# A change to a kernel

A Trainium2 kernel in raw Bass. Each change is traced through the code before it is run; then its result is given, and at the end why.

## The inputs

From the reference program:

~~~python
kernel_name = 'mk_rec_standalone_d1_rec_r8_55eb64'
_drawn_inputs = setup_inputs
def setup_inputs(seed: int=0):
    np.random.seed(seed)
    _w = jnp.asarray
    def _rec_inputs():
        import jax
        import jax.numpy as jnp
        _rk = jax.random.key(seed)
        r_x = -0.000849101 + 1.0004 * jax.random.normal(jax.random.fold_in(_rk, 1), (512, 39, 16), jnp.float32)
        return r_x
    r_x = _rec_inputs()
    def _L0_rec_setup():
        import jax, jax.numpy as jnp
        import numpy as np
        LAYER_SIZES = [128, 128, 128]
        F0 = 39
        D = 16
        B = 256
        key = jax.random.key(seed)
        ks = jax.random.split(key, 4)
        field_nums = [F0, LAYER_SIZES[0] // 2, LAYER_SIZES[1] // 2]
        x = jax.random.normal(ks[0], (B, F0, D), dtype=jnp.float32)
        W0 = jax.random.normal(ks[1], (F0 * field_nums[0], LAYER_SIZES[0]), dtype=jnp.float32) * 0.05
        W1 = jax.random.normal(ks[2], (F0 * field_nums[1], LAYER_SIZES[1]), dtype=jnp.float32) * 0.05
        W2 = jax.random.normal(ks[3], (F0 * field_nums[2], LAYER_SIZES[2]), dtype=jnp.float32) * 0.05
        b0 = jnp.zeros((LAYER_SIZES[0],), jnp.float32)
        b1 = jnp.zeros((LAYER_SIZES[1],), jnp.float32)
        b2 = jnp.zeros((LAYER_SIZES[2],), jnp.float32)
        return {'x': x, 'W0': W0, 'W1': W1, 'W2': W2, 'b0': b0, 'b1': b1, 'b2': b2}
    _L0_rec_all = _L0_rec_setup()
    _L0_rec_in = {k: v for k, v in _L0_rec_all.items() if k in ('W0', 'W1', 'W2', 'b0', 'b1', 'b2')}
    del _L0_rec_all
    return {'r_x': r_x, 'L0_rec_W0': _L0_rec_in['W0'], 'L0_rec_W1': _L0_rec_in['W1'], 'L0_rec_W2': _L0_rec_in['W2'], 'L0_rec_b0': _L0_rec_in['b0'], 'L0_rec_b1': _L0_rec_in['b1'], 'L0_rec_b2': _L0_rec_in['b2']}
def setup_inputs(seed=0):
    import zlib
    import numpy as np
    out = dict(_drawn_inputs(seed))
    spreads = {'L0_rec_b0': (0.0, 0.308), 'L0_rec_b1': (0.0, 0.481), 'L0_rec_b2': (0.0, 0.486)}
    factors = {}
    for name, (base, spread) in spreads.items():
        noise = np.random.default_rng([zlib.crc32(name.encode()), seed]).standard_normal(out[name].shape)
        drawn = base * np.exp(spread * noise) if base else spread * noise
        out[name] = jnp.asarray(drawn.astype(out[name].dtype))
    for name, factor in factors.items():
        out[name] = (out[name] * factor).astype(out[name].dtype)
    return out
~~~

## The kernel

This version passes the check below.

~~~python
from contextlib import ExitStack
import concourse.bass as bass
from concourse import mybir
F32 = mybir.dt.float32
F32R = mybir.dt.float32r
ALU = mybir.AluOpType
ACT = mybir.ActivationFunctionType
AX_X = mybir.AxisListType.X
FIELDS = 39
DIM = 16
BATCH = 512
SIZE = 128
HALF = SIZE // 2
COLS = BATCH * DIM
N = 512
BLOCKS = COLS // N
PAIRS = BLOCKS // 2
BB = N // DIM
SHIFTS = FIELDS // 2 + 1
PER = 3
T0 = -(-SHIFTS // PER)
P0 = PER * FIELDS
P0_LAST = (SHIFTS - PER * (T0 - 1)) * FIELDS
T12 = -(-FIELDS // 2)
G = 2
TILES = (T0, T12, T12)
KINDS = ("WPWP", "PWPWPPVPPV", "PPWPVPPWPV")
G12 = len(KINDS[1])
SCHEDULE = "111112100122221001212222"
SCHEDULE_1 = "112222222111000011111222"
WHOLE_RING, RAW_RING, HI_RING, LO_RING = 4, 4, 6, 4
V_LAG = 2
XREP_AT = 5
RELU0_AT = 21
RELU1_AT = 0
RELU2_AT = 3
SUM1_AT = 7
SUM2_AT = 8
assert KINDS[1][-1] == KINDS[2][-1] == "V"
def steps(schedule):
    seen, full = [0, 0, 0], []
    for c in schedule:
        layer = int(c)
        full.append((layer, seen[layer], KINDS[layer][seen[layer]]))
        seen[layer] += 1
    assert seen == [len(k) for k in KINDS]
    return full
STEP = steps(SCHEDULE)
STEP_1 = steps(SCHEDULE_1)
def order(j):
    if isinstance(j, int):
        return [e for e in (STEP_1 if j == 1 else STEP) if 0 <= j + (1, 0, -1)[e[0]] < BLOCKS]
    return STEP
def before(kinds, j, pos):
    here = sum(e[2] in kinds for e in order(j)[:pos])
    if isinstance(j, int):
        return here + sum(e[2] in kinds for i in range(-1, j) for e in order(i))
    return before(kinds, 1, 0) + (j - 1) * sum(e[2] in kinds for e in STEP) + here
def tiles_of(layer, g):
    return range(G * g, min(G * g + G, TILES[layer]))
def rows_of(layer, t):
    if layer == 0:
        return P0 if t < T0 - 1 else P0_LAST
    return 128
def weight_places():
    place, n = {}, {"split": 0, "whole": 0}
    for layer, g, kind in sorted(STEP):
        for t in tiles_of(layer, g):
            if kind != "W":
                place[layer, t] = n["split"]
                n["split"] += 1
            elif layer:
                place[layer, t] = n["whole"]
                n["whole"] += 1
            else:
                place[layer, t] = t
    return place, n["split"], n["whole"]
PLACE, N_SPLIT, N_WHOLE = weight_places()
SPLIT_TILES = [[t for l, g, k in sorted(STEP) if l == layer and k != "W" for t in tiles_of(l, g)]
               for layer in range(3)]
SPLIT_FROM = [PLACE[layer, ts[0]] for layer, ts in enumerate(SPLIT_TILES)]
SPLIT_COUNT = [len(ts) for ts in SPLIT_TILES]
SPLIT0 = [(PLACE[0, tiles_of(0, g)[0]], tiles_of(0, g)) for g, k in enumerate(KINDS[0]) if k != "W"]
SPLIT2_BEFORE = (1, 6)
ASIDE = 6
assert len(SPLIT0) > 0 and SPLIT_COUNT[1] <= 16 and SPLIT_COUNT[2] <= 16
def cin(nc, x, x0, w0a, w0b, w1, w2, w_rest, b, out):
    with ExitStack() as ctx:
        def sb(name, shape, dt=F32):
            return ctx.enter_context(nc.sbuf_tensor(name, shape, dt))
        def psum(name, shape):
            return ctx.enter_context(nc.psum_tensor(name, shape, F32))
        def sem(name):
            return ctx.enter_context(nc.semaphore(name))
        w0 = sb("w0", [P0, T0, SIZE])
        w_whole = sb("w_whole", [128, N_WHOLE, SIZE])
        w_hi = sb("w_hi", [128, N_SPLIT, SIZE], F32R)
        w_lo = sb("w_lo", [128, N_SPLIT, SIZE], F32R)
        bias = sb("bias", [128, 3])
        xfirst = sb("xfirst", [128, 1 + T0, N])
        xshift = xfirst[0:P0, 1:1 + T0, :]
        xwide = sb("xwide", [128, 2, T12, N])
        z_whole = sb("z_whole", [128, WHOLE_RING, G, N])
        z_raw = sb("z_raw", [128, RAW_RING, G, N])
        z_hi = sb("z_hi", [128, HI_RING, G, N], F32R)
        z_lo = sb("z_lo", [128, LO_RING, G, N], F32R)
        direct = sb("direct", [128, 2, N])
        last = sb("last", [128, N])
        sums01 = sb("sums01", [128, BATCH])
        sums2 = sb("sums2", [128, BATCH])
        acc = [psum(f"acc{l}", [128, N]) for l in range(3)]
        h = [psum("h0", [128, N]), psum("h1", [128, N])]
        xrep_psum = psum("xrep_psum", [128, N])
        z_psum = psum("z_psum", [128, G, N])
        stage = [None, xwide[:, 1, T12 - 4:T12, :].rearrange("p a (b s) -> p (a b) s", s=SIZE),
                 xwide[:, 1, T12 - 8:T12 - 4, :].rearrange("p a (b s) -> p (a b) s", s=SIZE)]
        w0t = direct[:].rearrange("p a (b s) -> p (a b) s", s=SIZE)[0:P0, 0:T0, :]
        w0_in = sem("w0_in")
        w0_folded = sem("w0_folded")
        w_staged = [None, sem("w1_staged"), sem("w2_staged")]
        w_whole_in = sem("w_whole_in")
        w_hi_made = sem("w_hi_made")
        w_lo_made = sem("w_lo_made")
        w1_lo_made = sem("w1_lo_made")
        bias_in = sem("bias_in")
        xfirst_in = sem("xfirst_in")
        xfirst_head_in = sem("xfirst_head_in")
        xw_in = [[sem(f"xw_in{p}_{g}") for g in range(G12)] for p in range(2)]
        made = {k: sem(f"z_made_{k}") for k in "WPV"}
        hi_made = sem("hi_made")
        lo_made = {"P": sem("lo_made_P"), "V": sem("lo_made_V")}
        whole_used = sem("whole_used")
        split_used = sem("split_used")
        xrep_ready = sem("xrep_ready")
        h_ready = [sem("h0_ready"), sem("h1_ready")]
        acc_read = [sem(f"acc_read{l}") for l in range(3)]
        summed = sem("summed")
        out_sent = sem("out_sent")
        def step_of(pair, par):
            return 2 * pair + 1 + par
        def slot(kinds, pair, par, pos, ring):
            j = step_of(pair, par)
            return before(kinds, j if isinstance(j, int) else 3 + par, pos) % ring
        for kinds, ring in (("W", WHOLE_RING), ("P", RAW_RING), ("PV", HI_RING), ("PV", LO_RING)):
            assert 2 * sum(e[2] in kinds for e in STEP) % ring == 0
        def place_of(j, layer):
            return [e[:2] for e in order(j)].index((layer, len(KINDS[layer]) - 1))
        def made_all(j, layer):
            kind = KINDS[layer][-1]
            return made[kind], before(kind, j, place_of(j, layer)) + 1
        def ready(eng, semaphore, value):
            if not isinstance(value, int) or value > 0:
                eng.wait_ge(semaphore, value)
        def take(eng, z, hi, lo, layer, g):
            n = len(tiles_of(layer, g))
            rows = P0 if layer == 0 else 128
            if layer and g == G12 - 1:
                under = slice(HALF, 128)
                eng.tensor_tensor(lo[:, 0:n - 1, :], z[:, 0:n - 1, :], hi[:, 0:n - 1, :].bitcast(F32), ALU.subtract)
                return eng.tensor_tensor(hi[under, n - 1, :], z[under, n - 1, :], hi[under, n - 1, :].bitcast(F32),
                                         ALU.subtract)
            return eng.tensor_tensor(lo[0:rows, 0:n, :], z[0:rows, 0:n, :], hi[0:rows, 0:n, :].bitcast(F32),
                                     ALU.subtract)
        block = ctx.enter_context(nc.Block())
        @block.sync
        def _(sp):
            def load_first(j, landed, slots=range(1 + T0)):
                src = bass.AP(x0.tensor, x0.offset + 128 * (1 + T0) * N * j + N * slots[0],
                              [[(1 + T0) * N, 128], [1, len(slots) * N]])
                sp.dma_start(xfirst[:, slots[0]:slots[-1] + 1, :], src).then_inc(landed, 16)
            def load_wide(j, half, g):
                src = bass.AP(x.tensor, x.offset + 128 * T12 * N * j + 128 * G * N * g, [[G * N, 128], [1, G * N]])
                sp.dma_start(xwide[:, half, G * g:G * (g + 1), :], src).then_inc(xw_in[half][g], 16)
            def refill(pair, par):
                j = step_of(pair, par)
                for pos, (layer, g, kind) in enumerate(order(j)):
                    if layer == 0 and g == len(KINDS[0]) - 1 and not (isinstance(j, int) and j + 2 >= BLOCKS):
                        sp.wait_ge(*made_all(j, 0))
                        load_first(j + 2, xfirst_in)
                    if layer == 2 and not (isinstance(j, int) and j + 1 >= BLOCKS):
                        sp.wait_ge(made[kind], before(kind, j, pos) + 1)
                        load_wide(j + 1, par, g)
            sp.dma_start(w0[:], w0a).then_inc(w0_in, 16)
            sp.dma_start(w0t, w0b).then_inc(w0_in, 16)
            load_first(0, xfirst_head_in, range(0, 1 + 2 * G))
            load_first(0, xfirst_in, range(1 + 2 * G, 1 + T0))
            sp.dma_start(bias[:], b).then_inc(bias_in, 16)
            sp.dma_start(stage[1][:, 0:SPLIT_COUNT[1], :], w1).then_inc(w_staged[1], 16)
            for g in range(ASIDE):
                load_wide(0, 0, g)
                if g == 0:
                    sp.dma_start(w_whole[:], w_rest).then_inc(w_whole_in, 16)
            sp.wait_ge(*made_all(-1, 0))
            load_first(1, xfirst_in)
            sp.dma_start(stage[2][:, 0:SPLIT_COUNT[2], :], w2).then_inc(w_staged[2], 16)
            for g in range(ASIDE, G12):
                load_wide(0, 0, g)
            for g in range(ASIDE):
                load_wide(1, 1, g)
            sp.wait_ge(*made_all(0, 0))
            load_first(2, xfirst_in)
            sp.wait_ge(w1_lo_made, 1)
            sp.wait_ge(w_lo_made, len(SPLIT0) + 1)
            for g in range(ASIDE, G12):
                load_wide(1, 1, g)
            for par in range(2):
                refill(0, par)
            with sp.Fori(1, PAIRS - 2) as pair:
                for par in range(2):
                    refill(pair, par)
            for par in range(2):
                refill(PAIRS - 2, par)
            done = BATCH - BB
            sp.wait_ge(summed, 2 * BLOCKS - 1)
            sp.dma_start(out[0:HALF, :], sums01[HALF:SIZE, :]).then_inc(out_sent, 16)
            sp.dma_start(out[HALF:SIZE, :], sums01[0:HALF, :]).then_inc(out_sent, 16)
            sp.dma_start(out[SIZE:2 * SIZE, 0:done], sums2[:, 0:done]).then_inc(out_sent, 16)
            sp.wait_ge(summed, 2 * BLOCKS)
            sp.dma_start(out[SIZE:2 * SIZE, done:BATCH], sums2[:, done:BATCH]).then_inc(out_sent, 16)
            sp.wait_ge(out_sent, 64)
        @block.vector
        def _(dve):
            def products(pair, par, pos):
                j = step_of(pair, par)
                layer, g, kind = order(j)[pos]
                n = len(tiles_of(layer, g))
                rows = P0 if layer == 0 else 128
                if layer == 0:
                    first = isinstance(j, int) and j == -1
                    if g == 0:
                        dve.wait_ge(xrep_ready, j + 2)
                    if first and g == 0:
                        dve.wait_ge(xfirst_head_in, 16)
                    elif g == (2 if first else 0):
                        dve.wait_ge(xfirst_in, 16 * (j + 2))
                    in0 = xrep_psum[0:P0, None, :].to_broadcast([P0, n, N])
                    in1 = xshift[:, G * g:G * g + n, :]
                elif layer == 1:
                    if g == 0:
                        dve.wait_ge(h_ready[0], 2 * (j + 1))
                    dve.wait_ge(xw_in[1 - par][g], 16 * (pair + par + 1))
                    in0 = h[0][:, None, :].to_broadcast([128, n, N])
                    in1 = xwide[:, 1 - par, G * g:G * g + n, :]
                else:
                    if g == 0:
                        dve.wait_ge(h_ready[1], 2 * j)
                    in0 = h[1][:, None, :].to_broadcast([128, n, N])
                    in1 = xwide[:, par, G * g:G * g + n, :]
                number = before(kind, j, pos)
                if kind == "W":
                    ready(dve, whole_used, number - WHOLE_RING + 1)
                    dst = z_whole[0:rows, slot("W", pair, par, pos, WHOLE_RING), 0:n, :]
                elif kind == "P":
                    ready(dve, lo_made["P"], number - RAW_RING + 1)
                    dst = z_raw[0:rows, slot("P", pair, par, pos, RAW_RING), 0:n, :]
                else:
                    ready(dve, lo_made["V"], number)
                    dst = z_psum[0:rows, 0:n, :]
                nc.vector.tensor_tensor(dst, in0, in1, ALU.mult).then_inc(made[kind], 1)
            def subtract(pair, par, pos):
                j = step_of(pair, par)
                layer, g, _ = order(j)[pos]
                number = before("PV", j, pos)
                dve.wait_ge(hi_made, number + 1)
                ready(dve, split_used, number - LO_RING + 1)
                take(nc.vector, z_psum,
                     z_hi[:, slot("PV", pair, par, pos, HI_RING)],
                     z_lo[:, slot("PV", pair, par, pos, LO_RING)], layer, g).then_inc(lo_made["V"], 1)
            def sum_direct(j, half):
                dve.wait_ge(acc_read[1], j + 1)
                nc.vector.tensor_reduce(sums01[:, bass.ds(BB * j, BB)],
                                        direct[:, half, :].rearrange("p (b d) -> p b d", d=DIM),
                                        AX_X, ALU.add).then_inc(summed, 1)
            def sum_last(j):
                dve.wait_ge(acc_read[2], j + 1)
                nc.vector.tensor_reduce(sums2[:, bass.ds(BB * j, BB)],
                                        last[:].rearrange("p (b d) -> p b d", d=DIM),
                                        AX_X, ALU.add).then_inc(summed, 1)
            def step(pair, par):
                j = step_of(pair, par)
                late = []
                if (not isinstance(j, int) or j > 0) and order(j - 1)[-1][2] == "V":
                    late.append((V_LAG - 1, pair + par - 1, 1 - par, len(order(j - 1)) - 1))
                for pos, (layer, g, kind) in enumerate(order(j)):
                    while late and (kind == "V" or pos > late[0][0]):
                        subtract(*late.pop(0)[1:])
                    if pos == SUM1_AT and not (isinstance(j, int) and j < 1):
                        sum_direct(j - 1, par)
                    if pos == SUM2_AT and not (isinstance(j, int) and j < 2):
                        sum_last(j - 2)
                    products(pair, par, pos)
                    if kind == "V":
                        late.append((pos + V_LAG, pair, par, pos))
                for p in late[:-1] if order(j)[-1][2] == "V" else late:
                    subtract(*p[1:])
            dve.wait_ge(w0_in, 32)
            nc.vector.tensor_tensor(w0[:], w0[:], w0t, ALU.add).then_inc(w0_folded, 1)
            for pos in range(len(order(-1))):
                products(-1, 0, pos)
            a, n = SPLIT_FROM[1], SPLIT_COUNT[1]
            dve.wait_ge(w_hi_made, len(SPLIT0) + 1)
            nc.vector.tensor_tensor(w_lo[:, a:a + n, :], stage[1][:, 0:n, :], w_hi[:, a:a + n, :].bitcast(F32),
                                    ALU.subtract).then_inc(w1_lo_made, 1)
            step(-1, 1)
            for par in range(2):
                step(0, par)
            with dve.Fori(1, PAIRS - 1) as pair:
                for par in range(2):
                    step(pair, par)
            for par in range(2):
                step(PAIRS - 1, par)
            subtract(PAIRS - 1, 1, len(order(BLOCKS)) - 1)
            sum_last(BLOCKS - 1)
        @block.gpsimd
        def _(pool):
            def subtract(pair, par, pos):
                j = step_of(pair, par)
                layer, g, _ = order(j)[pos]
                number = before("PV", j, pos)
                pool.wait_ge(hi_made, number + 1)
                ready(pool, split_used, number - LO_RING + 1)
                take(nc.gpsimd, z_raw[:, slot("P", pair, par, pos, RAW_RING)],
                     z_hi[:, slot("PV", pair, par, pos, HI_RING)],
                     z_lo[:, slot("PV", pair, par, pos, LO_RING)], layer, g).then_inc(lo_made["P"], 1)
            def step(pair, par):
                j = step_of(pair, par)
                for pos, (layer, g, kind) in enumerate(order(j)):
                    if (layer, g) == SPLIT2_BEFORE and isinstance(j, int) and j == 0:
                        split(stage[2][:, 0:SPLIT_COUNT[2], :], SPLIT_FROM[2], SPLIT_COUNT[2], 128, len(SPLIT0) + 2)
                    if kind == "P":
                        subtract(pair, par, pos)
            def split(raw, a, n, rows, hi_count):
                pool.wait_ge(w_hi_made, hi_count)
                nc.gpsimd.tensor_tensor(w_lo[0:rows, a:a + n, :], raw, w_hi[0:rows, a:a + n, :].bitcast(F32),
                                        ALU.subtract).then_inc(w_lo_made, 1)
            for i, (a, ts) in enumerate(SPLIT0):
                split(w0[:, ts[0]:ts[-1] + 1, :], a, len(ts), P0, i + 1)
            for par in range(2):
                step(-1, par)
            for par in range(2):
                step(0, par)
            with pool.Fori(1, PAIRS - 1) as pair:
                for par in range(2):
                    step(pair, par)
            for par in range(2):
                step(PAIRS - 1, par)
        @block.tensor
        def _(pe):
            def contract(pair, par, pos):
                j = step_of(pair, par)
                layer, g, kind = order(j)[pos]
                ts = tiles_of(layer, g)
                last_g = g == len(KINDS[layer]) - 1
                dst = acc[layer][:, :]
                number = before(kind, j, pos)
                def matmul(w, z, t, first, final):
                    rows = rows_of(layer, t)
                    return nc.tensor.matmul(dst, w[0:rows, PLACE[layer, t], :], z[0:rows, t - G * g, :],
                                            start=first and t == 0,
                                            stop=final and t == TILES[layer] - 1)
                if g == 0:
                    if layer == 2 and isinstance(j, int) and j == 1:
                        pe.wait_ge(w_lo_made, len(SPLIT0) + 1)
                    ready(pe, acc_read[layer], j + (1, 0, -1)[layer])
                if kind == "W":
                    pe.wait_ge(made["W"], number + 1)
                    z = z_whole[:, slot("W", pair, par, pos, WHOLE_RING)]
                    for t in ts:
                        mm = matmul(w0 if layer == 0 else w_whole, z, t, True, True)
                    mm.then_inc(whole_used, 1)
                    return
                if isinstance(j, int) and j == -1:
                    pe.wait_ge(w_lo_made, len(SPLIT0))
                pe.wait_ge(hi_made, before("PV", j, pos) + 1)
                hi = z_hi[:, slot("PV", pair, par, pos, HI_RING)]
                stacked = ts[-1] if layer and last_g else None
                ts = [t for t in ts if t != stacked]
                for t in ts:
                    matmul(w_hi, hi, t, True, False)
                for t in ts:
                    matmul(w_lo, hi, t, False, False)
                pe.wait_ge(lo_made[kind], number + 1)
                lo = z_lo[:, slot("PV", pair, par, pos, LO_RING)]
                for t in ts:
                    mm = matmul(w_hi, lo, t, False, stacked is None)
                if stacked is not None:
                    matmul(w_hi, hi, stacked, False, False)
                    mm = matmul(w_lo, hi, stacked, False, True)
                mm.then_inc(split_used, 1)
            def step(pair, par):
                for pos in range(len(order(step_of(pair, par)))):
                    contract(pair, par, pos)
            pe.wait_ge(w0_folded, 1)
            step(-1, 0)
            pe.wait_ge(w_whole_in, 16)
            pe.wait_ge(w1_lo_made, 1)
            step(-1, 1)
            for par in range(2):
                step(0, par)
            with pe.Fori(1, PAIRS - 1) as pair:
                for par in range(2):
                    step(pair, par)
            for par in range(2):
                step(PAIRS - 1, par)
        @block.scalar
        def _(act):
            def high_part(pair, par, pos):
                j = step_of(pair, par)
                layer, g, kind = order(j)[pos]
                n = len(tiles_of(layer, g))
                rows = P0 if layer == 0 else 128
                act.wait_ge(made[kind], before(kind, j, pos) + 1)
                ready(act, split_used, before("PV", j, pos) - HI_RING + 1)
                if kind == "P":
                    src = z_raw[0:rows, slot("P", pair, par, pos, RAW_RING), 0:n, :]
                else:
                    src = z_psum[0:rows, 0:n, :]
                nc.scalar.copy(z_hi[0:rows, slot("PV", pair, par, pos, HI_RING), 0:n, :], src).then_inc(hi_made, 1)
            def relu(dst, src, layer, rows):
                return nc.scalar.activation(dst, src, ACT.Relu, bias=bias[rows, layer:layer + 1])
            def wait_acc(layer, j):
                if KINDS[layer][-1] == "W":
                    act.wait_ge(whole_used, before("W", j, place_of(j, layer)) + 1)
                else:
                    act.wait_ge(split_used, before("PV", j, place_of(j, layer)) + 1)
            def copy_xrep(j):
                if isinstance(j, int) and j == -1:
                    act.wait_ge(xfirst_head_in, 16)
                else:
                    act.wait_ge(xfirst_in, 16 * (j + 2))
                if not isinstance(j, int) or j >= 0:
                    act.wait_ge(*made_all(j - 1, 0))
                nc.scalar.copy(xrep_psum[0:P0, :], xfirst[0:P0, 0, :]).then_inc(xrep_ready, 1)
            def relu0(j, half):
                wait_acc(0, j)
                if not isinstance(j, int) or j >= 0:
                    act.wait_ge(*made_all(j, 1))
                a = acc[0]
                relu(h[0][0:HALF, :], a[0:HALF, :], 0, slice(0, HALF)).then_inc(h_ready[0], 1)
                relu(h[0][HALF:, :], a[0:HALF, :], 0, slice(0, HALF)).then_inc(h_ready[0], 1)
                relu(direct[HALF:, half, :], a[HALF:, :], 0, slice(HALF, SIZE)).then_inc(acc_read[0], 1)
            def relu1(j, half):
                wait_acc(1, j - 1)
                if not isinstance(j, int) or j > 1:
                    act.wait_ge(*made_all(j - 1, 2))
                a = acc[1]
                relu(h[1][0:HALF, :], a[HALF:, :], 1, slice(HALF, SIZE)).then_inc(h_ready[1], 1)
                relu(h[1][HALF:, :], a[HALF:, :], 1, slice(HALF, SIZE)).then_inc(h_ready[1], 1)
                relu(direct[0:HALF, half, :], a[0:HALF, :], 1, slice(0, HALF)).then_inc(acc_read[1], 1)
            def relu2(j):
                wait_acc(2, j - 1)
                relu(last[:], acc[2][:, :], 2, slice(0, SIZE)).then_inc(acc_read[2], 1)
            def step(pair, par):
                j = step_of(pair, par)
                def has(low, high):
                    return not isinstance(j, int) or low <= j <= high
                for pos, (layer, g, kind) in enumerate(order(j)):
                    if (layer, g) == (0, 0) if isinstance(j, int) and j == 0 else \
                            pos == XREP_AT and has(0, BLOCKS - 2):
                        copy_xrep(j)
                    if pos == RELU0_AT and has(1, BLOCKS - 2):
                        relu0(j, par)
                    if pos == RELU1_AT and has(1, BLOCKS):
                        relu1(j, par)
                    if pos == RELU2_AT and has(2, BLOCKS):
                        relu2(j)
                    if isinstance(j, int) and j == 0 and (layer, g) == SPLIT2_BEFORE:
                        split_layer(2)
                    if kind != "W":
                        high_part(pair, par, pos)
                if isinstance(j, int) and j == 0:
                    relu0(j, par)
            def split(raw, a, n, rows):
                nc.scalar.copy(w_hi[0:rows, a:a + n, :], raw).then_inc(w_hi_made, 1)
            def split_layer(layer):
                act.wait_ge(w_staged[layer], 16)
                split(stage[layer][:, 0:SPLIT_COUNT[layer], :], SPLIT_FROM[layer], SPLIT_COUNT[layer], 128)
            copy_xrep(-1)
            act.wait_ge(w0_folded, 1)
            for a, ts in SPLIT0:
                split(w0[:, ts[0]:ts[-1] + 1, :], a, len(ts), P0)
            for pos, (_, _, kind) in enumerate(order(-1)):
                if kind != "W":
                    high_part(-1, 0, pos)
            split_layer(1)
            act.wait_ge(bias_in, 16)
            relu0(-1, 0)
            step(-1, 1)
            for par in range(2):
                step(0, par)
            with act.Fori(1, PAIRS - 1) as pair:
                for par in range(2):
                    step(pair, par)
            for par in range(2):
                step(PAIRS - 1, par)
            relu2(BLOCKS + 1)
def kernel(r_x, L0_rec_W0, L0_rec_W1, L0_rec_W2, L0_rec_b0, L0_rec_b1, L0_rec_b2):
    import numpy as np
    import concourse.bacc as bacc
    from concourse.bass_utils import run_bass_kernel_spmd
    x = np.asarray(r_x).transpose(1, 0, 2).reshape(FIELDS, BLOCKS, N).transpose(1, 0, 2)
    w0 = np.asarray(L0_rec_W0).reshape(FIELDS, FIELDS, SIZE)
    w0a = np.zeros((PER, FIELDS, T0, SIZE), np.float32)
    w0b = np.zeros((PER, FIELDS, T0, SIZE), np.float32)
    f = np.arange(FIELDS)
    for s in range(SHIFTS):
        g = (f + s) % FIELDS
        w0a[s // T0, :, s % T0] = w0[f, g]
        if s:
            w0b[s // T0, :, s % T0] = w0[g, f]
    pairs = [(t, T12 + t if t < T12 - 1 else t) for t in range(T12)]
    def tiled(w):
        w = w.reshape(FIELDS, HALF, SIZE)
        return w[pairs].reshape(T12, 128, SIZE).transpose(1, 0, 2)
    def some(w, layer, whole):
        return w[:, [t for g, k in enumerate(KINDS[layer]) if (k == "W") == whole for t in tiles_of(layer, g)]]
    def swapped(w):
        return np.concatenate([w[..., HALF:], w[..., :HALF]], axis=-1)
    w1 = tiled(swapped(np.asarray(L0_rec_W1)))
    w2 = tiled(np.asarray(L0_rec_W2))
    x0 = np.zeros((BLOCKS, 128, 1 + T0, N), np.float32)
    for a in range(PER):
        x0[:, FIELDS * a:FIELDS * (a + 1), 0] = x
        for t in range(T0):
            x0[:, FIELDS * a:FIELDS * (a + 1), 1 + t] = x[:, (f + T0 * a + t) % FIELDS]
    arrays = {
        "x": np.repeat(x[:, pairs].reshape(BLOCKS, G12, G, 2, N).transpose(0, 1, 3, 2, 4), HALF, axis=2),
        "x0": x0,
        "w0a": w0a.reshape(P0, T0, SIZE),
        "w0b": w0b.reshape(P0, T0, SIZE),
        "w1": some(w1, 1, False),
        "w2": some(w2, 2, False),
        "w_rest": np.concatenate([some(w1, 1, True), some(w2, 2, True)], axis=1),
        "b": np.stack([np.asarray(L0_rec_b0), swapped(np.asarray(L0_rec_b1)), np.asarray(L0_rec_b2)], axis=1),
    }
    arrays = {k: np.ascontiguousarray(v) for k, v in arrays.items()}
    nc = bacc.Bacc("TRN2", target_bir_lowering=False, num_devices=1,
                   dynamic_dma_scratch_size=1024)
    args = [nc.dram_tensor(k, v.shape, F32, kind="ExternalInput").ap() for k, v in arrays.items()]
    out = nc.dram_tensor("out", (2 * SIZE, BATCH), F32, kind="ExternalOutput").ap()
    cin(nc, *args, out)
    r = run_bass_kernel_spmd(nc, [arrays], core_ids=[0])
    return np.ascontiguousarray(r.results[0]["out"].T)
~~~

## The check

Each version is built for the chip and then run in the instruction-level simulator with its race detector on. The run must end, and the outputs must be finite and agree with the reference within bounds. A version can fail by a data race, a semaphore race, a deadlock, NaN or inf, wrong values, a read of memory that it has not written, or a refusal by the build. The simulator fills memory that was never written with NaN and refuses most reads of bytes that still belong to an earlier tile.

## Change 1, to the kernel above

~~~diff
--- before.py
+++ after.py
@@ -27,7 +27,8 @@
 KINDS = ("WPWP", "PWPWPPVPPV", "PPWPVPPWPV")
 G12 = len(KINDS[1])
 SCHEDULE = "111112100122221001212222"
-SCHEDULE_1 = "112222222111000011111222"
+SCHEDULE_0 = "111100001111112222222222"
+SCHEDULE_1 = "111222222211000011111222"
 WHOLE_RING, RAW_RING, HI_RING, LO_RING = 4, 4, 6, 4
 V_LAG = 2
 XREP_AT = 5
@@ -46,10 +47,10 @@
     assert seen == [len(k) for k in KINDS]
     return full
 STEP = steps(SCHEDULE)
-STEP_1 = steps(SCHEDULE_1)
+BEGIN = [steps(SCHEDULE_0), steps(SCHEDULE_1)]
 def order(j):
     if isinstance(j, int):
-        return [e for e in (STEP_1 if j == 1 else STEP) if 0 <= j + (1, 0, -1)[e[0]] < BLOCKS]
+        return [e for e in (BEGIN[j] if 0 <= j < len(BEGIN) else STEP) if 0 <= j + (1, 0, -1)[e[0]] < BLOCKS]
     return STEP
 def before(kinds, j, pos):
     here = sum(e[2] in kinds for e in order(j)[:pos])
@@ -82,7 +83,7 @@
 SPLIT_COUNT = [len(ts) for ts in SPLIT_TILES]
 SPLIT0 = [(PLACE[0, tiles_of(0, g)[0]], tiles_of(0, g)) for g, k in enumerate(KINDS[0]) if k != "W"]
 SPLIT2_BEFORE = (1, 6)
-ASIDE = 6
+WARM_START, WARM_H0 = 16, 8
 assert len(SPLIT0) > 0 and SPLIT_COUNT[1] <= 16 and SPLIT_COUNT[2] <= 16
 def cin(nc, x, x0, w0a, w0b, w1, w2, w_rest, b, out):
     with ExitStack() as ctx:
@@ -92,7 +93,7 @@
             return ctx.enter_context(nc.psum_tensor(name, shape, F32))
         def sem(name):
             return ctx.enter_context(nc.semaphore(name))
-        w0 = sb("w0", [P0, T0, SIZE])
+        w0 = sb("w0", [128, T0, SIZE])
         w_whole = sb("w_whole", [128, N_WHOLE, SIZE])
         w_hi = sb("w_hi", [128, N_SPLIT, SIZE], F32R)
         w_lo = sb("w_lo", [128, N_SPLIT, SIZE], F32R)
@@ -105,6 +106,7 @@
         z_hi = sb("z_hi", [128, HI_RING, G, N], F32R)
         z_lo = sb("z_lo", [128, LO_RING, G, N], F32R)
         direct = sb("direct", [128, 2, N])
+        zeros = sb("zeros", [128, N], F32R)
         last = sb("last", [128, N])
         sums01 = sb("sums01", [128, BATCH])
         sums2 = sb("sums2", [128, BATCH])
@@ -114,7 +116,7 @@
         z_psum = psum("z_psum", [128, G, N])
         stage = [None, xwide[:, 1, T12 - 4:T12, :].rearrange("p a (b s) -> p (a b) s", s=SIZE),
                  xwide[:, 1, T12 - 8:T12 - 4, :].rearrange("p a (b s) -> p (a b) s", s=SIZE)]
-        w0t = direct[:].rearrange("p a (b s) -> p (a b) s", s=SIZE)[0:P0, 0:T0, :]
+        w0t = direct[:].rearrange("p a (b s) -> p (a b) s", s=SIZE)[:, 0:T0, :]
         w0_in = sem("w0_in")
         w0_folded = sem("w0_folded")
         w_staged = [None, sem("w1_staged"), sem("w2_staged")]
@@ -122,6 +124,8 @@
         w_hi_made = sem("w_hi_made")
         w_lo_made = sem("w_lo_made")
         w1_lo_made = sem("w1_lo_made")
+        w2_lo_made = sem("w2_lo_made")
+        zeros_made = sem("zeros_made")
         bias_in = sem("bias_in")
         xfirst_in = sem("xfirst_in")
         xfirst_head_in = sem("xfirst_head_in")
@@ -180,28 +184,30 @@
                     if layer == 2 and not (isinstance(j, int) and j + 1 >= BLOCKS):
                         sp.wait_ge(made[kind], before(kind, j, pos) + 1)
                         load_wide(j + 1, par, g)
+            load_first(0, xfirst_head_in, range(0, 1 + G))
             sp.dma_start(w0[:], w0a).then_inc(w0_in, 16)
             sp.dma_start(w0t, w0b).then_inc(w0_in, 16)
-            load_first(0, xfirst_head_in, range(0, 1 + 2 * G))
-            load_first(0, xfirst_in, range(1 + 2 * G, 1 + T0))
+            load_first(0, xfirst_in, range(1 + G, 1 + T0))
+            sp.dma_start(stage[1][:, 0:SPLIT_COUNT[1], :], w1).then_inc(w_staged[1], 16)
+            load_wide(0, 0, 0)
+            sp.dma_start(w_whole[:], w_rest).then_inc(w_whole_in, 16)
             sp.dma_start(bias[:], b).then_inc(bias_in, 16)
-            sp.dma_start(stage[1][:, 0:SPLIT_COUNT[1], :], w1).then_inc(w_staged[1], 16)
-            for g in range(ASIDE):
+            for g in range(1, 4):
                 load_wide(0, 0, g)
-                if g == 0:
-                    sp.dma_start(w_whole[:], w_rest).then_inc(w_whole_in, 16)
             sp.wait_ge(*made_all(-1, 0))
             load_first(1, xfirst_in)
+            for g in range(4, 6):
+                load_wide(0, 0, g)
             sp.dma_start(stage[2][:, 0:SPLIT_COUNT[2], :], w2).then_inc(w_staged[2], 16)
-            for g in range(ASIDE, G12):
+            for g in range(6, G12):
                 load_wide(0, 0, g)
-            for g in range(ASIDE):
+            for g in range(G12 - 4):
                 load_wide(1, 1, g)
             sp.wait_ge(*made_all(0, 0))
             load_first(2, xfirst_in)
             sp.wait_ge(w1_lo_made, 1)
-            sp.wait_ge(w_lo_made, len(SPLIT0) + 1)
-            for g in range(ASIDE, G12):
+            sp.wait_ge(w2_lo_made, 1)
+            for g in range(G12 - 4, G12):
                 load_wide(1, 1, g)
             for par in range(2):
                 refill(0, par)
@@ -231,7 +237,7 @@
                         dve.wait_ge(xrep_ready, j + 2)
                     if first and g == 0:
                         dve.wait_ge(xfirst_head_in, 16)
-                    elif g == (2 if first else 0):
+                    elif g == (1 if first else 0):
                         dve.wait_ge(xfirst_in, 16 * (j + 2))
                     in0 = xrep_psum[0:P0, None, :].to_broadcast([P0, n, N])
                     in1 = xshift[:, G * g:G * g + n, :]
@@ -279,7 +285,7 @@
             def step(pair, par):
                 j = step_of(pair, par)
                 late = []
-                if (not isinstance(j, int) or j > 0) and order(j - 1)[-1][2] == "V":
+                if (not isinstance(j, int) or j > 1) and order(j - 1)[-1][2] == "V":
                     late.append((V_LAG - 1, pair + par - 1, 1 - par, len(order(j - 1)) - 1))
                 for pos, (layer, g, kind) in enumerate(order(j)):
                     while late and (kind == "V" or pos > late[0][0]):
@@ -291,17 +297,24 @@
                     products(pair, par, pos)
                     if kind == "V":
                         late.append((pos + V_LAG, pair, par, pos))
-                for p in late[:-1] if order(j)[-1][2] == "V" else late:
+                kept = order(j)[-1][2] == "V" and not (isinstance(j, int) and j == 0)
+                for p in late[:-1] if kept else late:
                     subtract(*p[1:])
+            def split(layer):
+                a, n = SPLIT_FROM[layer], SPLIT_COUNT[layer]
+                dve.wait_ge(w_hi_made, len(SPLIT0) + layer)
+                return nc.vector.tensor_tensor(w_lo[:, a:a + n, :], stage[layer][:, 0:n, :],
+                                               w_hi[:, a:a + n, :].bitcast(F32), ALU.subtract)
+            zero = z_whole[:, WHOLE_RING - 1, 0, :]
+            nc.vector.memset(zero, 0.0)
+            nc.vector.tensor_copy(zeros[:], zero).then_inc(zeros_made, 1)
             dve.wait_ge(w0_in, 32)
             nc.vector.tensor_tensor(w0[:], w0[:], w0t, ALU.add).then_inc(w0_folded, 1)
             for pos in range(len(order(-1))):
                 products(-1, 0, pos)
-            a, n = SPLIT_FROM[1], SPLIT_COUNT[1]
-            dve.wait_ge(w_hi_made, len(SPLIT0) + 1)
-            nc.vector.tensor_tensor(w_lo[:, a:a + n, :], stage[1][:, 0:n, :], w_hi[:, a:a + n, :].bitcast(F32),
-                                    ALU.subtract).then_inc(w1_lo_made, 1)
+            split(1).then_inc(w1_lo_made, 1)
             step(-1, 1)
+            split(2).then_inc(w2_lo_made, 1)
             for par in range(2):
                 step(0, par)
             with dve.Fori(1, PAIRS - 1) as pair:
@@ -325,8 +338,6 @@
             def step(pair, par):
                 j = step_of(pair, par)
                 for pos, (layer, g, kind) in enumerate(order(j)):
-                    if (layer, g) == SPLIT2_BEFORE and isinstance(j, int) and j == 0:
-                        split(stage[2][:, 0:SPLIT_COUNT[2], :], SPLIT_FROM[2], SPLIT_COUNT[2], 128, len(SPLIT0) + 2)
                     if kind == "P":
                         subtract(pair, par, pos)
             def split(raw, a, n, rows, hi_count):
@@ -334,7 +345,7 @@
                 nc.gpsimd.tensor_tensor(w_lo[0:rows, a:a + n, :], raw, w_hi[0:rows, a:a + n, :].bitcast(F32),
                                         ALU.subtract).then_inc(w_lo_made, 1)
             for i, (a, ts) in enumerate(SPLIT0):
-                split(w0[:, ts[0]:ts[-1] + 1, :], a, len(ts), P0, i + 1)
+                split(w0[0:P0, ts[0]:ts[-1] + 1, :], a, len(ts), P0, i + 1)
             for par in range(2):
                 step(-1, par)
             for par in range(2):
@@ -360,7 +371,7 @@
                                             stop=final and t == TILES[layer] - 1)
                 if g == 0:
                     if layer == 2 and isinstance(j, int) and j == 1:
-                        pe.wait_ge(w_lo_made, len(SPLIT0) + 1)
+                        pe.wait_ge(w2_lo_made, 1)
                     ready(pe, acc_read[layer], j + (1, 0, -1)[layer])
                 if kind == "W":
                     pe.wait_ge(made["W"], number + 1)
@@ -390,8 +401,14 @@
             def step(pair, par):
                 for pos in range(len(order(step_of(pair, par)))):
                     contract(pair, par, pos)
+            def keep_clock(n):
+                for _ in range(n):
+                    nc.tensor.matmul(acc[2][:, :], zeros[:, 0:SIZE], zeros[:], start=True, stop=True)
+            pe.wait_ge(zeros_made, 1)
+            keep_clock(WARM_START)
             pe.wait_ge(w0_folded, 1)
             step(-1, 0)
+            keep_clock(WARM_H0)
             pe.wait_ge(w_whole_in, 16)
             pe.wait_ge(w1_lo_made, 1)
             step(-1, 1)
@@ -478,7 +495,7 @@
             copy_xrep(-1)
             act.wait_ge(w0_folded, 1)
             for a, ts in SPLIT0:
-                split(w0[:, ts[0]:ts[-1] + 1, :], a, len(ts), P0)
+                split(w0[0:P0, ts[0]:ts[-1] + 1, :], a, len(ts), P0)
             for pos, (_, _, kind) in enumerate(order(-1)):
                 if kind != "W":
                     high_part(-1, 0, pos)
@@ -500,14 +517,15 @@
     from concourse.bass_utils import run_bass_kernel_spmd
     x = np.asarray(r_x).transpose(1, 0, 2).reshape(FIELDS, BLOCKS, N).transpose(1, 0, 2)
     w0 = np.asarray(L0_rec_W0).reshape(FIELDS, FIELDS, SIZE)
-    w0a = np.zeros((PER, FIELDS, T0, SIZE), np.float32)
-    w0b = np.zeros((PER, FIELDS, T0, SIZE), np.float32)
+    w0a = np.zeros((128, T0, SIZE), np.float32)
+    w0b = np.zeros((128, T0, SIZE), np.float32)
     f = np.arange(FIELDS)
     for s in range(SHIFTS):
         g = (f + s) % FIELDS
-        w0a[s // T0, :, s % T0] = w0[f, g]
+        rows = FIELDS * (s // T0) + f
+        w0a[rows, s % T0] = w0[f, g]
         if s:
-            w0b[s // T0, :, s % T0] = w0[g, f]
+            w0b[rows, s % T0] = w0[g, f]
     pairs = [(t, T12 + t if t < T12 - 1 else t) for t in range(T12)]
     def tiled(w):
         w = w.reshape(FIELDS, HALF, SIZE)
@@ -526,8 +544,8 @@
     arrays = {
         "x": np.repeat(x[:, pairs].reshape(BLOCKS, G12, G, 2, N).transpose(0, 1, 3, 2, 4), HALF, axis=2),
         "x0": x0,
-        "w0a": w0a.reshape(P0, T0, SIZE),
-        "w0b": w0b.reshape(P0, T0, SIZE),
+        "w0a": w0a,
+        "w0b": w0b,
         "w1": some(w1, 1, False),
         "w2": some(w2, 2, False),
         "w_rest": np.concatenate([some(w1, 1, True), some(w2, 2, True)], axis=1),
~~~

### Trace

1. Hunks in order.
 - SCHEDULE_0 is new and SCHEDULE_1 changes; `BEGIN[j]` serves j = 0 and 1.
 - ASIDE is replaced by warm-up counts 16 and 8.
 - w0, w0t, w0a and w0b grow from 117 to 128 rows.
 - New SBUF tensor `zeros` [128, 512] F32R; new semaphores w2_lo_made and zeros_made.
 - SP start-up loads are reordered; the head load covers xfirst slots 0..2; the late half-1 loads are groups 6..9, behind w1_lo_made and w2_lo_made.
 - DVE: xfirst_in is waited at g == 1; the carried subtract is dropped between j = 0 and j = 1; layer 2's low split moves here from Pool; a memset and a copy come first.
 - PE: zero matmuls into acc[2]; layer 2 waits w2_lo_made.
 - ACT and Pool layer-0 splits slice w0[0:P0].

2. Schedules. SCHEDULE_0 holds ten 1s, four 0s and ten 2s; SCHEDULE_1 the same, so `assert seen == ...` holds. order(-1) is layer 0: W P W P. order(0) loses layer 2 and has 14 entries: layer 1 g0..3, layer 0 g0..3, layer 1 g4..9. order(1): layer 1 g0..2, layer 2 g0..6, layer 1 g3..4, layer 0 g0..3, layer 1 g5..9, layer 2 g7..9. Totals by kind match STEP, so `before(kinds, 1, 0) + (j - 1) * ...` and the ring slots stay right. PLACE sorts the unchanged STEP.

3. Start loads. Does any product read xfirst early? g0 uses xshift 0..1, which are xfirst slots 1..2, inside `range(0, 1 + G)`, under xfirst_head_in 16. g1 begins at slot 3 and waits xfirst_in 16. The ACT copy reads slot 0 under the head wait. load_first(1) sits behind made_all(-1, 0), which follows both waits. No early read.

4. Staging. T12 = 20, so stage[1] is half 1 tiles 16..19 (groups 8, 9) and stage[2] tiles 12..15 (groups 6, 7). load_wide(1,1,0..5) fills tiles 0..11, touching neither. Groups 6..9 follow `sp.wait_ge(w1_lo_made, 1)` and `sp.wait_ge(w2_lo_made, 1)`; each low split waited for its ACT high copy, so both readers are done.

5. Split counts. SPLIT0 has two entries, so w_hi_made reaches 2, then 3 (layer 1), then 4 (layer 2). `len(SPLIT0) + layer` gives 3 and 4. w_lo_made now ends at 2; the waits for 3 are gone from SP and PE, leaving PE's wait for 2 at j = -1. Since step_of(-1, 1) = 0, split(2) runs after step 0, and ACT makes count 4 inside step 0 before layer 1 g6 (pos 10). It waits only for w_staged[2], a DMA behind made_all(-1, 0). No cycle.

6. Carried subtract. In step 0 the V products are at pos 10 and 13. The first is subtracted before pos 13, the second at the end because `kept` is false. Step 1 has j > 1 false, so nothing is repeated. Step 2 picks up (0, 0, 23), the last V of step 1. Each V is subtracted once.

7. Deadlock around j = 1. ACT relu1(1) at pos 0 needs PE to finish layer 1 g9 of step 0, whose lo comes from that end-of-step subtract, already issued. DVE pos 3 then sees h_ready[1] = 2. sum_direct(0, 0) at pos 7 needs acc_read[1] >= 1, from the same relu1. relu0(1) at pos 21 waits for layer 1 g9, which is DVE pos 20. PE layer 2 waits w2_lo_made, incremented before DVE enters step 1. copy_xrep(1) needs xfirst_in 48; SP issues load_first(2) after made_all(0, 0), pos 7 of step 0. All reachable. A middle step such as j = 8 and the final j = 16 still use STEP, untouched.

8. w0 rows. w0a and w0b are [128, 7, 128] on the host; both DMAs write all 128 rows, so the fold reads written bytes. Row 39*(s//7)+f reproduces the old [s//7, f]. w0t covers 896 of direct's 1024 columns, and ACT writes direct only after w0_folded.

9. Space, bytes per partition: w0 3584, w_whole 4096, w_hi and w_lo 35840, bias about 32, xfirst 16384, xwide 81920, z_whole 16384, z_raw 16384, z_hi 24576, z_lo 16384, direct 4096, last 2048, sums 4096, zeros 2048. Sum 227872. The SBUF page of the Trainium skill gives 224 KiB active, 229376; less the 1024 scratch leaves 228352. It fits by 480 bytes, unless the builder reserves more, which the lines do not show. PSUM stays at eight banks.

10. Warm matmuls. `zeros[:, 0:SIZE]` and `zeros[:]` are both F32R and 128 rows, and `zeros[:]` has 512 columns: one bank. PE waits zeros_made. acc[2] has no reader until relu2 at j = 2, and layer 2's own tile 0 uses start=True, overwriting. Values unaffected.

11. Where the zeros come from: `nc.vector.memset(zero, 0.0)` then `nc.vector.tensor_copy(zeros[:], zero).then_inc(zeros_made, 1)`. The memset writes z_whole slot 3, tile 0, 512 fp32 words; the very next DVE instruction reads those same words. What orders the two? The memset carries no then_inc, and no wait_ge stands between them; the first wait on that queue is `dve.wait_ge(w0_in, 32)`, after the copy. The VectorE page of the Trainium skill states that the drain between Vector instructions does not make a same-engine read after a write safe: with no semaphore, a tensor_copy was measured reading the tail of the preceding output stale. So queue order does not close it.

12. Do the other DVE hazards rest on queue order as well? z_psum is read by the DVE subtract and rewritten by the next DVE V product, and that pair has `ready(dve, lo_made["V"], number)`, a wait on DVE's own increment. A V product and its subtract have hi_made between them. The memset and copy are the pair left bare. zeros_made orders only the copy with PE.

13. Later use of slot 3: W number 3 falls at layer 1 g3 of step 0, with whole_used threshold 0, hence no ring wait. Before it DVE waited h_ready[0] >= 2, which runs through ACT relu0(-1), PE's split_used and PE's zeros_made wait. The copy is therefore finished before that overwrite. Only memset to copy is open.

14. Weighing. Schedules, counts, staging and PSUM use close. The unguarded write and read of z_whole slot 3 come at the very start on every schedule, ahead of anything else. The forecast is that the race detector reports this pair. The doubt is whether the detector takes adjacent Vector instructions as ordered by their queue; if it does, a pass is likely, with the 480-byte margin a smaller risk.

Verdict before the run: it fails with a data race (chance of passing: 33 in 100).

### Result

The version failed with a data race.

~~~text
RaceCondition: Single-core race (core 0)
READ(z_whole) without proper synchronization with prior op WRITE(z_whole) which is DVE instruction #1, but this READ is only synchronized with DVE instructions through #0.
Prior Instruction I-386 : DVE Memset out=[dt.float32@z_whole_set+3072:[[4096, 128], [1, 512]]] mode=Const constant=0 
Current Instruction I-387 : DVE TensorCopy out=[dt.float32r@zeros_set:[[512, 128], [1, 512]]] in=[dt.float32@z_whole_set+3072:[[4096, 128], [1, 512]]]  update:S[zeros_made]++1
~~~

## Trying a fix

Step 11 found it: I-386, the Memset and DVE instruction #1, writes `z_whole` at 3072; I-387, the TensorCopy, reads those 512 words synchronized only through #0. The memset must signal `zeros_made`, DVE must wait for 1, and PE for 2, the copy's completion.

~~~diff
--- before.py
+++ after.py
@@ -307,5 +307,6 @@
                                                w_hi[:, a:a + n, :].bitcast(F32), ALU.subtract)
             zero = z_whole[:, WHOLE_RING - 1, 0, :]
-            nc.vector.memset(zero, 0.0)
+            nc.vector.memset(zero, 0.0).then_inc(zeros_made, 1)
+            dve.wait_ge(zeros_made, 1)
             nc.vector.tensor_copy(zeros[:], zero).then_inc(zeros_made, 1)
             dve.wait_ge(w0_in, 32)
@@ -405,5 +406,5 @@
                 for _ in range(n):
                     nc.tensor.matmul(acc[2][:, :], zeros[:, 0:SIZE], zeros[:], start=True, stop=True)
-            pe.wait_ge(zeros_made, 1)
+            pe.wait_ge(zeros_made, 2)
             keep_clock(WARM_START)
             pe.wait_ge(w0_folded, 1)
~~~

The wait orders the copy after the memset. The copy's increment follows DVE's wait for 1, so sharing `zeros_made` adds no semaphore race, and PE's wait for 2 covers the copy. No memory or semaphore is added. The remaining risk is a later fault that this early stop hid, in the new schedules or the moved layer 2 split; recounting those waits finds them reachable, so a pass is likely. Chance of passing: 88 in 100.

The patched version passed the check.

The pass confirms that the memset-to-copy pair was the only fault this check found, and that the moved layer 2 split and both new schedules close in the simulator; the patched version was not run on a chip. The patch cures the fault and keeps every part of the change. It gives up only an overlap between the memset and the copy. The wait and PE's threshold of 2 were not tested apart.

## Why change 1 failed

The rule comes from the VectorE page of the Trainium skill and the message together: queue order and the drain do not make a same-engine read after a write safe. The reader needs a wait that follows from the writer's completion, either directly or through another engine, as `hi_made` does between a V product and its subtract, or an explicit drain between the two. The earlier kernel had neither instruction.

The page measured such stale tails on trn2, so a chip could copy stale words into `zeros`. By the code, `zeros` feeds only `keep_clock` matmuls into `acc[2]`, which layer 2's tile 0 later overwrites with `start` true, so harm to the output is doubtful; not run.

The trace in hindsight. Step 11 decided it: it quoted the memset without an increment and the copy right behind it, and applied the stale-read measurement. Step 13 then showed that the later reuse of slot 3 is ordered. Both steps hold.

Recounted: the byte sum in step 9 is 227872, 480 below 228352; W number 3 falls on layer 1 g3 of step 0; the layer 2 high split makes count 4.

The result settles the doubt in step 14 about whether the detector takes neighbouring Vector instructions as ordered: it does not. The patched version keeps the same tensors, schedules and warm-up matmuls, so its pass also closes the space doubt and the deadlock questions of steps 5 to 7 for the build and simulator.

To carry over. When a change adds a Vector instruction that reads what an earlier Vector instruction wrote, look for a chain of semaphores that starts at the writer's completion and ends in a wait before the reader; a semaphore on the reader that serves another engine does not order the two.
